# Gated cross-attention followed by a top-1 routed expert feed-forward layer

A Trainium2 kernel in raw Bass, and a series of changes to it. Each change is traced through the code, then its result is given.

The sizes are D = 256, I = 512, E = 8 and T = 16 token tiles of 128 tokens, handled as PAIRS = 8 pairs. In the first phase each pair passes through staggered stages on all engines: layer norm, attention scores, softmax, readout into `row`, a second norm and router logits, while the gate and up weights are split into `w_hi` and `w_lo`. Finished rows are stored to `rows_by_token`, token slots are computed, and the second phase then gathers 23 tiles by expert, runs the feed-forward matmuls and scatters the results. `one.close()` frees the first-phase buffers, so `w_dn` and later buffers reuse their bytes, with `w_dn` starting where `row` starts. Counting semaphores order the work across engines and queues, including the sync queue's `load_down` transfers into bytes that first-phase buffers have left.

## The inputs

The reference program's inputs, by name, type and shape:

~~~text
x: float32 [32, 64, 256]
ctx_2048: float32 [32, 64, 256]
mask_BxS2_bk0: bool [32, 64]
g_xattn: float32 [1]
g_ffn: float32 [1]
L0_ffn_router_w: float32 [256, 8]
L0_ffn_gate_w: float32 [8, 256, 512]
L0_ffn_up_w: float32 [8, 256, 512]
L0_ffn_down_w: float32 [8, 512, 256]
~~~

## The kernel

This version passes the check below.

~~~python
from contextlib import ExitStack
import concourse.bass as bass
from concourse import mybir
from concourse.alu_op_type import AluOpType as ALU
F32 = mybir.dt.float32
F32R = mybir.dt.float32r
BF16 = mybir.dt.bfloat16
F16 = mybir.dt.float16
I32 = mybir.dt.int32
U8 = mybir.dt.uint8
ACT = mybir.ActivationFunctionType
AX = mybir.AxisListType
P = 128
NEG = -1e30
EPS = 1e-5
class Steps:
    def __init__(self, engine, sem):
        self.engine, self.sem, self.base, self.n = engine, sem, 0, 0
    def done(self, instruction, apart=None):
        instruction.then_inc(self.sem, 1)
        self.n += 1
        if apart:
            return apart(self.engine, (self.sem, self.base + self.n))
        self.engine.wait_ge(self.sem, self.base + self.n)
    def mark(self, instruction):
        instruction.then_inc(self.sem, 1)
        self.n += 1
        return self.base + self.n
    def enter(self, i, per_turn):
        self.start, self.base, self.n = self.base + self.n, self.base + self.n + i * per_turn, 0
    def leave(self, turns, per_turn):
        assert self.n == per_turn, (self.n, per_turn)
        self.base, self.n = self.start + turns * per_turn, 0
def apart_after(met):
    def apart(engine, *waits):
        waits = [(s, v if isinstance(v, int) else engine.to_reg(v)) for s, v in waits]
        engine.wait_ge(met, 1)
        for s, v in waits:
            wait(engine, s, v)
    return apart
class At:
    def __init__(self, i, of, c):
        self.i, self.of, self.c = i, of, c
    def __add__(self, d):
        return At(self.i, self.of, self.c + d)
    def __sub__(self, d):
        return At(self.i, self.of, self.c - d)
    @property
    def n(self):
        return self.c if self.i is None else self.i * self.of + self.c
    def slot(self, ring):
        return self.c % ring
    def use(self, ring):
        return self.c // ring if self.i is None else self.i * (self.of // ring) + self.c // ring
def wait(engine, sem, value):
    if not isinstance(value, int) or value > 0:
        engine.wait_ge(sem, value)
def gated_block(nc, x, ctx, mask, g_xattn, g_ffn, router_w, gate_w, up_w, down_w, out):
    B, S, D = x.shape
    E, _, I = gate_w.shape
    TOK = B * S
    T = TOK // P
    PAIRS = T // 2
    KD, KI = D // P, I // P
    SLOTS = (TOK - E) // P + E
    SL = SLOTS + 1
    COLS = D + 4
    WM = KD * I
    WDN = KI * D
    SCALE = 1.0 / float(D) ** 0.5
    x_v = x.rearrange("b s d -> (b s) d").rearrange("(t p) d -> p t d", p=P)
    ctx_v = ctx.rearrange("b s d -> (b s) d").rearrange("(t p) d -> p t d", p=P)
    out_v = out.rearrange("b s d -> (b s) d")
    mask_v = mask.rearrange("(t b) m -> b t m", b=2)
    table = nc.dram_tensor("rows_by_token", [TOK, COLS], F32).ap()
    table_v = table.rearrange("(t p) c -> p t c", p=P)
    def gate_up(w, e):
        return w[bass.ds(e, 1), :, :].rearrange("a (k p) n -> p (a k) n", p=P)
    with ExitStack() as stack:
        def sb(name, shape, dt=F32, on=stack):
            return on.enter_context(nc.sbuf_tensor(name, shape, dt))
        def pb(name, on, shape=(P, 512)):
            return on.enter_context(nc.psum_tensor(name, list(shape), F32))
        def sem(name):
            return stack.enter_context(nc.semaphore(name))
        w_hi = sb("w_hi", [P, E * 2 * WM], F32R)
        w_lo = sb("w_lo", [P, E * 2 * WM], F32R)
        ident = sb("ident", [P, P])
        xg = sb("xg", [P, 4, COLS])
        slot_idx = sb("slot_idx", [P, SL], I32)
        gather_now = sb("gather_now", [P, 4], I32)
        scatter_now = sb("scatter_now", [P, 2], I32)
        tile_expert = sb("tile_expert", [1, SL], I32)
        stage = sb("stage", [P, 2, 2, WM])
        ones_b = sb("ones_b", [P, P], BF16)
        tri_b = sb("tri_b", [P, P], BF16)
        onehot = sb("onehot", [P, E, T], BF16)
        tanhs = sb("tanhs", [P, 2])
        ones8 = sb("ones8", [P, E])
        rev8 = sb("rev8", [P, E])
        keep = sb("keep", [P, E, T])
        tok_m = sb("tok_m", [P, T])
        iota_p = sb("iota_p", [P, P], F16)
        iota_sl = sb("iota_sl", [P, SL])
        thr = sb("thr", [P, T])
        route = sb("route", [P, T, E])
        best = sb("best", [P, T])
        one = ExitStack()
        a = lambda name, shape, dt=F32: sb(name, shape, dt, one)
        row = a("row", [P, T, COLS])
        bias = a("bias", [2, T, P], BF16)
        any2 = a("any2", [2, T], BF16)
        batch_of = a("batch_of", [2, P], BF16)
        gates = a("gates", [P, 2])
        coef_x = a("coef_x", [P, T])
        bn1 = a("bn1", [P, 2, 6])
        mv1 = a("mv1", [P, 2, 2])
        ve1 = a("ve1", [P, 2])
        rs1 = a("rs1", [P, 2])
        rmax = a("rmax", [P, 2])
        nmax = a("nmax", [P, 2])
        rsum = a("rsum", [P, 2])
        ctx_sb = a("ctx_sb", [P, 2, 2, D])
        xn = a("xn", [P, 2, D])
        xnT = a("xnT", [P, KD, 2 * P])
        ctxT = a("ctxT", [P, KD, 2 * P])
        probs = a("probs", [P, 2, P])
        probsT = a("probsT", [P, 2, P])
        x2n = a("x2n", [P, 2, D])
        x2nT = a("x2nT", [P, KD, 2 * P])
        router = a("router", [P, KD, E])
        bn2 = a("bn2", [P, 2, 6])
        mv2 = a("mv2", [P, 2, 2])
        ve2 = a("ve2", [P, 2])
        minus_half = a("minus_half", [P, 2])
        cs = a("cs", [P, 2])
        ez = a("ez", [P, 2, E])
        sig = a("sig", [P, 2, E])
        top = a("top", [P, 2])
        mask2 = x2nT[0:2, :, :].rearrange("b k t -> b (k t)").bitcast(U8).rearrange("b (t m) -> b t m", t=T)
        mask_words = x2nT[0:2, :, :].bitcast(I32)
        ps_x = pb("ps_x", one, (P, KD, 2 * P))
        ps_c = pb("ps_c", one, (P, KD, 2 * P))
        ps_s = pb("ps_s", one)
        ps_p = pb("ps_p", one)
        ps_r = pb("ps_r", one, (P, 2, D))
        ps_x2 = pb("ps_x2", one, (P, KD, 2 * P))
        ps_l = pb("ps_l", one, (P, 2, 256))
        ps_b = pb("ps_b", one)
        one.close()
        w_dn = sb("w_dn", [P, E * WDN])
        fx = sb("fx", [P, D])
        fxT_hi = sb("fxT_hi", [P, KD, P], F32R)
        fxT_lo = sb("fxT_lo", [P, KD, P], F32R)
        sil = sb("sil", [P, I])
        h = sb("h", [P, I])
        hT = sb("hT", [P, KI, P])
        yo = sb("yo", [P, 2, D])
        upto = sb("upto", [P, E, T])
        rank = sb("rank", [P, E, T])
        over = sb("over", [P, E, T])
        ntile = sb("ntile", [P, E])
        tend = sb("tend", [P, E])
        tstart = sb("tstart", [P, E])
        pos = sb("pos", [P, T])
        pos_i = sb("pos_i", [P, T], I32)
        pos_a = sb("pos_a", [P, T], I32)
        a_of = sb("a_of", [P, T])
        b_of = sb("b_of", [P, T])
        a_val = sb("a_val", [P, T, SL], F16)
        b_hot = sb("b_hot", [P, T, P], F16)
        past = sb("past", [1, SL, E])
        past_n = sb("past_n", [1, SL])
        pf_g = pb("pf_g", stack)
        pf_u = pb("pf_u", stack)
        pf_x = pb("pf_x", stack, (P, KD, P))
        pf_h = pb("pf_h", stack, (P, KI, P))
        pf_y = pb("pf_y", stack)
        x_in = [sem(f"x_in{s}") for s in range(2)]
        ctx_in = [sem(f"ctx_in{s}") for s in range(2)]
        small_in = sem("small_in")
        mask_in = sem("mask_in")
        gate_in = [sem(f"gate_in{s}") for s in range(2)]
        up_in = [sem(f"up_in{s}") for s in range(2)]
        down_in = sem("down_in")
        row_out = [sem(f"row_out{s}") for s in range(2)]
        gathered = [sem(f"gathered{s}") for s in range(4)]
        stored = [sem(f"stored{s}") for s in range(2)]
        mask_clear = sem("mask_clear")
        keep_ready = sem("keep_ready")
        const_ready = sem("const_ready")
        bias_ready = sem("bias_ready")
        any_ready = sem("any_ready")
        tanh_ready = sem("tanh_ready")
        valid_ready = sem("valid_ready")
        (scores_ready, negmax_ready, exp_done, pT_done, pT_ready, readout_done, x2_done,
         var1_ready, rstd1_ready, xn_ready, xT_done, xnT_ready, cT_done, ctxT_ready,
         var2_ready, rstd2_ready, x2n_ready, x2T_done, x2nT_ready, logits_done,
         expz_done, route_ready, whi_ready, wlo_ready) = [sem(n) for n in (
            "scores_ready", "negmax_ready", "exp_done", "pT_done", "pT_ready", "readout_done",
            "x2_done", "var1_ready", "rstd1_ready", "xn_ready", "xT_done", "xnT_ready", "cT_done",
            "ctxT_ready", "var2_ready", "rstd2_ready", "x2n_ready", "x2T_done", "x2nT_ready",
            "logits_done", "expz_done", "route_ready", "whi_ready",
            "wlo_ready")]
        nb2_ready = sem("nb2_ready")
        cs_ready = sem("cs_ready")
        onehot_ready = sem("onehot_ready")
        counts_done, hot_ready, slots_done, idx_ready, expert_ready = [
            sem(n) for n in ("counts_done", "hot_ready", "slots_done",
                             "idx_ready", "expert_ready")]
        (g_done, u_done, silu_done, h_ready, hT_done, hT_ready, down_done, y_ready, fx_ready,
         fxT_done, xhi_ready, xlo_ready, idx_copied) = [sem(n) for n in (
            "g_done", "u_done", "silu_done", "h_ready", "hT_done", "hT_ready", "down_done",
            "y_ready", "fx_ready", "fxT_done", "xhi_ready", "xlo_ready", "idx_copied")]
        sidx_copied = sem("sidx_copied")
        dve_steps, act_steps, pool_steps = sem("dve_steps"), sem("act_steps"), sem("pool_steps")
        apart = apart_after(const_ready)
        block = stack.enter_context(nc.Block())
        DEPTH = 3
        TURNS = (PAIRS - DEPTH) // 2
        FTURNS = (SLOTS - 3) // 4
        def pairs(engine, body, steps=None, per_turn=0):
            for k in range(DEPTH):
                body(At(None, 0, k))
            with engine.Fori(0, TURNS) as i:
                if steps:
                    steps.enter(i, per_turn)
                for u in range(2):
                    body(At(i, 2, DEPTH + u))
            if steps:
                steps.leave(TURNS, per_turn)
            for k in range(DEPTH + 2 * TURNS, PAIRS + DEPTH):
                body(At(None, 0, k))
        def at_stage(k, d):
            return k.i is not None or 0 <= k.c - d < PAIRS
        def tiles(engine, body):
            body(At(None, 0, 0))
            with engine.Fori(0, FTURNS) as i:
                for u in range(4):
                    body(At(i, 4, 1 + u))
            for j in range(1 + 4 * FTURNS, SLOTS):
                body(At(None, 0, j))
        def last(j):
            return j.i is None and j.c == SLOTS - 1
        @block.sync
        def _(sp):
            def load_x(k):
                wait(sp, x_in[k.slot(2)], 16 * k.use(2))
                sp.dma_start(row[:, bass.ds(k.n * 2, 2), 0:D], x_v[:, bass.ds(k.n * 2, 2), :]).then_inc(x_in[k.slot(2)], 16)
            def load_ctx(k):
                wait(sp, readout_done, (k - 1).n)
                sp.dma_start(ctx_sb[:, k.slot(2), :, :], ctx_v[:, bass.ds(k.n * 2, 2), :]).then_inc(ctx_in[k.slot(2)], 16)
            def load_matrix(k, m):
                wait(sp, wlo_ready, 2 * (k - 2).n + m + 1)
                s = stage[:, k.slot(2), m, :].rearrange("p (k n) -> p k n", k=KD)
                sp.dma_start(s, gate_up((gate_w, up_w)[m], k.n)).then_inc((gate_in, up_in)[m][k.slot(2)], 16)
            def store_rows(k):
                sp.wait_ge(route_ready, (k + 1).n)
                wait(sp, row_out[k.slot(2)], 16 * k.use(2))
                sp.dma_start(table_v[:, bass.ds(k.n * 2, 2), :], row[:, bass.ds(k.n * 2, 2), :]).then_inc(row_out[k.slot(2)], 16)
            first = At(None, 0, 0)
            load_x(first)
            load_ctx(first)
            sp.wait_ge(mask_clear, 1)
            for b in range(2):
                sp.dma_start(mask2[b:b + 1, :, b * S:(b + 1) * S], mask_v[b:b + 1, :, :]).then_inc(mask_in, 16)
            sp.dma_start(gates[:, 0:1], g_xattn.partition_broadcast(P)).then_inc(small_in, 16)
            sp.dma_start(gates[:, 1:2], g_ffn.partition_broadcast(P)).then_inc(small_in, 16)
            load_x(first + 1)
            load_ctx(first + 1)
            load_matrix(first, 0)
            sp.dma_start(router[:, :, :], router_w.rearrange("(k p) e -> p k e", p=P)).then_inc(small_in, 16)
            load_matrix(first, 1)
            def turn(k):
                if k.i is not None or k.c + 2 < PAIRS:
                    load_x(k + 2)
                if k.i is not None or k.c + 1 < PAIRS:
                    load_matrix(k + 1, 0)
                    if k.i is not None or k.c > 0:
                        load_ctx(k + 1)
                    load_matrix(k + 1, 1)
                if at_stage(k, 3):
                    store_rows(k - 3)
            def load_down(e):
                sp.dma_start(w_dn[:, e * WDN:(e + 1) * WDN].rearrange("p (k n) -> p k n", k=KI),
                             down_w[e, :, :].rearrange("(k p) n -> p k n", p=P)).then_inc(down_in, 16)
            for c in range(DEPTH):
                turn(At(None, 0, c))
            turns = (PAIRS - 2 - DEPTH) // 2
            with sp.Fori(0, turns) as i:
                for u in range(2):
                    turn(At(i, 2, DEPTH + u))
            for c in range(DEPTH + 2 * turns, PAIRS + DEPTH):
                turn(At(None, 0, c))
                if c in (PAIRS - 1, PAIRS + 1):
                    pairs_out = (4, 6)[c > PAIRS]
                    for s in range(2):
                        sp.wait_ge(row_out[s], 16 * (pairs_out // 2))
                    for e in ((0, 1), (2,))[c > PAIRS]:
                        load_down(e)
                if c == PAIRS:
                    sp.wait_ge(readout_done, PAIRS)
                    for e in range(5, E):
                        load_down(e)
            for s in range(2):
                sp.wait_ge(row_out[s], 16 * (PAIRS // 2))
            for e in (3, 4):
                load_down(e)
        @block.gpsimd
        def _(pool):
            steps = Steps(pool, pool_steps)
            pool.memset(mask_words, 0).then_inc(mask_clear, 1)
            pool.memset(ident[:, :], 0.0)
            pool.memset(ones_b[:, :], 1.0)
            pool.memset(tri_b[:, :], 1.0)
            pool.memset(batch_of[:, :], 1.0)
            pool.memset(minus_half[:, :], -0.5)
            steps.done(pool.memset(ones8[:, :], 1.0))
            pool.affine_select(out=ident[:, :], in_=ident[:, :], compare_op=ALU.not_equal, fill=1.0,
                               base=0, pattern=[[-1, P]], channel_multiplier=1)
            pool.affine_select(out=tri_b[:, :], in_=tri_b[:, :], compare_op=ALU.is_gt, fill=0.0,
                               base=0, pattern=[[1, P]], channel_multiplier=-1)
            steps.done(pool.affine_select(out=batch_of[:, :], in_=batch_of[:, :], compare_op=ALU.is_ge, fill=0.0,
                                          base=0, pattern=[[1, P]], channel_multiplier=-S))
            pool.affine_select(out=batch_of[:, :], in_=batch_of[:, :], compare_op=ALU.is_ge, fill=0.0,
                               base=S - 1, pattern=[[-1, P]], channel_multiplier=S)
            loose = dict(allow_small_or_imprecise_dtypes=True)
            pool.iota(rev8[:, :], [[-1, E]], base=E, channel_multiplier=0, **loose).then_inc(const_ready, 1)
            steps.done(pool.memset(keep[:, :, :], 1.0))
            pool.affine_select(out=keep[:, :, :], in_=keep[:, :, :], compare_op=ALU.not_equal, fill=0.0,
                               base=0, pattern=[[0, E], [1, T]], channel_multiplier=0)
            pool.iota(thr[:, :], [[P, T]], base=0, channel_multiplier=0, **loose)
            pool.iota(iota_sl[:, :], [[1, SL]], base=0, channel_multiplier=0, **loose)
            pool.iota(iota_p[:, :], [[1, P]], base=0, channel_multiplier=0, **loose)
            pool.memset(xg[:, :, :], 0.0)
            pool.iota(tok_m[:, :], [[P, T]], base=-TOK, channel_multiplier=1, **loose).then_inc(keep_ready, 1)
            def split_lo(k, m):
                apart(pool, (whi_ready, 2 * k.n + m + 1))
                at = bass.ds(k.n * (2 * WM) + m * WM, WM)
                pool.tensor_tensor(w_lo[:, at], stage[:, k.slot(2), m, :], w_hi[:, at].bitcast(F32),
                                   ALU.subtract).then_inc(wlo_ready, 1)
            pool.wait_ge(const_ready, 1)
            def turn(k):
                r = k - 2
                if at_stage(k, 2):
                    apart(pool, (var2_ready, (r + 1).n))
                    pool.tensor_tensor(row[:, bass.ds(r.n * 2, 2), D], ve2[:, :], minus_half[:, :],
                                       ALU.pow).then_inc(rstd2_ready, 1)
                if at_stage(k, 0):
                    pool.wait_ge(var1_ready, (k + 1).n)
                    wait(pool, xn_ready, k.n)
                    pool.tensor_tensor(rs1[:, :], ve1[:, :], minus_half[:, :], ALU.pow).then_inc(rstd1_ready, 1)
                if at_stage(k, 1):
                    split_lo(k - 1, 0)
                    split_lo(k - 1, 1)
            pairs(pool, turn)
            def index_of(j, now, copied, count):
                if j.i is None:
                    return slot_idx[:, j.c:j.c + 1]
                pool.tensor_copy(now, slot_idx[:, bass.ds(j.n, 1)]).then_inc(copied, 1)
                apart(pool, (copied, count))
                return now
            def gather(j):
                s = j.slot(4)
                apart(pool, (y_ready, (j - 3).n))
                at = index_of(j, gather_now[:, s:s + 1], idx_copied, (j - 3).n)
                pool.indirect_dma_start(
                    xg[:, s, :], None, table, bass.IndirectOffsetOnAxis(ap=at, axis=0),
                    bounds_check=TOK - 1, oob_is_err=False).then_inc(gathered[s], 16)
            def scatter(j):
                s = j.slot(2)
                apart(pool, (y_ready, (j + 1).n), (stored[s], 16 * j.use(2)))
                at = index_of(j, scatter_now[:, s:s + 1], sidx_copied, (j + 1).n)
                pool.indirect_dma_start(
                    out_v, bass.IndirectOffsetOnAxis(ap=at, axis=0),
                    yo[:, s, :], None, bounds_check=TOK - 1, oob_is_err=False).then_inc(stored[s], 16)
            for s in range(2):
                pool.wait_ge(row_out[s], 16 * (PAIRS // 2))
            pool.wait_ge(idx_ready, 1)
            for c in range(3):
                gather(At(None, 0, c))
            def turn_f(j):
                if j.i is not None or j.c + 3 < SLOTS:
                    gather(j + 3)
                if j.i is not None or j.c > 0:
                    scatter(j - 1)
            turn_f(At(None, 0, 0))
            turns = (SLOTS - 4) // 4
            with pool.Fori(0, turns) as i:
                for u in range(4):
                    turn_f(At(i, 4, 1 + u))
            for j in range(1 + 4 * turns, SLOTS):
                turn_f(At(None, 0, j))
            scatter(At(None, 0, SLOTS - 1))
            for s in range(2):
                pool.wait_ge(stored[s], 16 * ((SLOTS + 1 - s) // 2))
        @block.scalar
        def _(act):
            act.wait_ge(small_in, 48)
            act.activation(tanhs[:, :], gates[:, :], ACT.Tanh).then_inc(tanh_ready, 1)
            def split_hi(k, m):
                act.wait_ge((gate_in, up_in)[m][k.slot(2)], 16 * (k.use(2) + 1))
                at = bass.ds(k.n * (2 * WM) + m * WM, WM)
                act.activation(w_hi[:, at], stage[:, k.slot(2), m, :], ACT.Copy).then_inc(whi_ready, 1)
            def turn(k):
                n, r, m = k - 1, k - 2, k - 3
                if at_stage(k, 1):
                    act.wait_ge(negmax_ready, (n + 1).n)
                    wait(act, pT_done, n.n)
                    wait(act, cs_ready, n.n)
                    for t in range(2):
                        e = act.activation(probs[:, t, :], ps_s[:, t * P:(t + 1) * P], ACT.Exp, bias=nmax[:, t:t + 1],
                                           scale=SCALE, accum_out=rsum[:, t:t + 1])
                    e.then_inc(exp_done, 1)
                if at_stage(k, 3):
                    act.wait_ge(logits_done, (m + 1).n)
                    wait(act, route_ready, m.n)
                    act.activation(ez[:, :, :], ps_l[:, :, 0:E], ACT.Exp, scale=-1.0).then_inc(expz_done, 1)
                if at_stage(k, 1):
                    act.wait_ge(pT_done, (n + 1).n)
                    wait(act, readout_done, n.n)
                    act.activation(probsT[:, :, :], ps_p[:, 0:2 * P].rearrange("p (t m) -> p t m", t=2),
                                   ACT.Copy).then_inc(pT_ready, 1)
                if at_stage(k, 0):
                    act.wait_ge(cT_done, (k + 1).n)
                    wait(act, scores_ready, k.n)
                    act.activation(ctxT[:, :, :], ps_c[:, :, :], ACT.Copy).then_inc(ctxT_ready, 1)
                if at_stage(k, 2):
                    act.wait_ge(nb2_ready, (r + 1).n)
                    wait(act, x2T_done, r.n)
                    for t in range(2):
                        q = row[:, bass.ds(r.n * 2 + t, 1), :].rearrange("p a c -> p (a c)")
                        i = act.activation(x2n[:, t, :], q[:, 0:D], ACT.Identity, bias=q[:, D + 1:D + 2],
                                           scale=q[:, D:D + 1])
                    i.then_inc(x2n_ready, 1)
                if at_stage(k, 0):
                    act.wait_ge(xT_done, (k + 1).n)
                    act.activation(xnT[:, :, :], ps_x[:, :, :], ACT.Copy).then_inc(xnT_ready, 1)
                if at_stage(k, 2):
                    act.wait_ge(x2T_done, (r + 1).n)
                    wait(act, logits_done, r.n)
                    act.activation(x2nT[:, :, :], ps_x2[:, :, :], ACT.Copy).then_inc(x2nT_ready, 1)
                if at_stage(k, 0):
                    split_hi(k, 0)
                    split_hi(k, 1)
            pairs(act, turn)
            def x_hi(j):
                act.wait_ge(fxT_done, (j + 1).n)
                wait(act, u_done, j.n)
                wait(act, xlo_ready, j.n)
                act.activation(fxT_hi[:, :, :], pf_x[:, :, :], ACT.Copy).then_inc(xhi_ready, 1)
            x_hi(At(None, 0, 0))
            def tile(j):
                act.wait_ge(g_done, (j + 1).n)
                wait(act, h_ready, j.n)
                act.activation(sil[:, :], pf_g[:, :], ACT.Silu).then_inc(silu_done, 1)
                if not last(j):
                    x_hi(j + 1)
                act.wait_ge(hT_done, (j + 1).n)
                wait(act, down_done, j.n)
                act.activation(hT[:, :, :], pf_h[:, :, :], ACT.Copy).then_inc(hT_ready, 1)
            tiles(act, tile)
        @block.vector
        def _(dve):
            steps = Steps(dve, dve_steps)
            done = steps.done
            def ln_stats(k, bn, mv, ve, ready):
                for t in range(2):
                    i = dve.bn_stats(bn[:, t, :], row[:, bass.ds(k.n * 2 + t, 1), 0:D].rearrange("p a c -> p (a c)"))
                done(i, apart)
                for t in range(2):
                    i = dve.bn_aggr(mv[:, t, :], bn[:, t, :])
                done(i)
                dve.tensor_scalar(ve[:, :], mv[:, :, 1], EPS, None, ALU.add).then_inc(ready, 1)
            def turn(k):
                n, r, m = k - 1, k - 2, k - 3
                if at_stage(k, 0):
                    dve.wait_ge(x_in[k.slot(2)], 16 * (k.use(2) + 1))
                    ln_stats(k, bn1, mv1, ve1, var1_ready)
                if k.i is None and k.c == 0:
                    dve.wait_ge(mask_in, 32)
                    dve.tensor_scalar(bias[:, :, :], mask2[:, :, :], 1.0, -NEG, ALU.subtract,
                                      ALU.mult).then_inc(bias_ready, 1)
                if k.i is None and k.c == 1:
                    dve.wait_ge(valid_ready, 1)
                    dve.wait_ge(tanh_ready, 1)
                    done(dve.tensor_scalar(coef_x[:, :], ps_b[:, 0:T], tanhs[:, 0:1], None, ALU.mult))
                if at_stage(k, 1):
                    dve.wait_ge(exp_done, (n + 1).n)
                    done(dve.reciprocal(cs[:, :], rsum[:, :]))
                    dve.tensor_tensor(cs[:, :], cs[:, :], coef_x[:, bass.ds(n.n * 2, 2)], ALU.mult).then_inc(cs_ready, 1)
                if at_stage(k, 2):
                    q = row[:, bass.ds(r.n * 2, 2), :]
                    dve.wait_ge(rstd2_ready, (r + 1).n)
                    dve.scalar_tensor_tensor(q[:, :, D + 1], mv2[:, :, 0], -1.0, q[:, :, D], ALU.mult,
                                             ALU.mult).then_inc(nb2_ready, 1)
                if at_stage(k, 0):
                    dve.wait_ge(rstd1_ready, (k + 1).n)
                    wait(dve, xT_done, k.n)
                    for t in range(2):
                        i = dve.tensor_scalar(xn[:, t, :], row[:, bass.ds(k.n * 2 + t, 1), 0:D].rearrange("p a c -> p (a c)"),
                                              mv1[:, t, 0:1], rs1[:, t:t + 1], ALU.subtract, ALU.mult)
                    i.then_inc(xn_ready, 1)
                if k.i is None and k.c == 0:
                    dve.tensor_reduce(any2[:, :], mask2[:, :, :], axis=AX.X, op=ALU.max).then_inc(any_ready, 1)
                if at_stage(k, 1):
                    dve.wait_ge(cs_ready, (n + 1).n)
                    dve.wait_ge(readout_done, (n + 1).n)
                    for t in range(2):
                        q = row[:, bass.ds(n.n * 2 + t, 1), 0:D].rearrange("p a c -> p (a c)")
                        i = dve.scalar_tensor_tensor(q, ps_r[:, t, :], cs[:, t:t + 1], q, ALU.mult, ALU.add)
                    i.then_inc(x2_done, 1)
                    apart(dve, (x2_done, (n + 1).n))
                    ln_stats(n, bn2, mv2, ve2, var2_ready)
                if at_stage(k, 0):
                    dve.wait_ge(scores_ready, (k + 1).n)
                    done(dve.tensor_reduce(rmax[:, :], ps_s[:, 0:2 * P].rearrange("p (t m) -> p t m", t=2),
                                           axis=AX.X, op=ALU.max))
                    dve.tensor_scalar(nmax[:, :], rmax[:, :], -SCALE, None, ALU.mult).then_inc(negmax_ready, 1)
                if at_stage(k, 3):
                    mt = bass.ds(m.n * 2, 2)
                    dve.wait_ge(expz_done, (m + 1).n)
                    done(dve.tensor_scalar(sig[:, :, :], ez[:, :, :], 1.0, None, ALU.add))
                    done(dve.reciprocal(sig[:, :, :], sig[:, :, :]))
                    done(dve.tensor_reduce(top[:, :], sig[:, :, :], axis=AX.X, op=ALU.max))
                    dve.tensor_copy(route[:, mt, :], sig[:, :, :])
                    dve.tensor_scalar(row[:, mt, D + 2], top[:, :], tanhs[:, 1:2], None, ALU.mult).then_inc(route_ready, 1)
            done(dve.memset(row[:, :, D + 3], 0.0))
            dve.wait_ge(const_ready, 1)
            pairs(dve, turn, steps, 2 * (2 + 1 + 2 + 1 + 3))
            tokens = lambda z: z[:, :].unsqueeze(2).to_broadcast([P, T, E])
            numbers = rev8[:, :].unsqueeze(1).to_broadcast([P, T, E])
            dve.wait_ge(route_ready, PAIRS)
            done(dve.tensor_reduce(best[:, :], route[:, :, :], axis=AX.X, op=ALU.max))
            done(dve.tensor_tensor(route[:, :, :], route[:, :, :], tokens(best), ALU.is_equal))
            done(dve.tensor_tensor(route[:, :, :], route[:, :, :], numbers, ALU.mult))
            dve.wait_ge(route_ready, PAIRS)
            done(dve.tensor_reduce(best[:, :], route[:, :, :], axis=AX.X, op=ALU.max))
            dve.tensor_tensor(onehot[:, :, :].rearrange("p e t -> p t e"), numbers, tokens(best),
                              ALU.is_equal).then_inc(onehot_ready, 1)
            dve.wait_ge(counts_done, 1)
            dve.wait_ge(keep_ready, 1)
            flat = lambda z: z[:, :, :].rearrange("p e t -> p (e t)")
            counts = ps_x[:, 0, 0:E * T]
            mark, met = steps.mark, lambda *steps_: [dve.wait_ge(dve_steps, v) for v in steps_]
            done(dve.tensor_tensor_scan(flat(upto), flat(keep), counts, 0.0, ALU.mult, ALU.add))
            over_at = mark(dve.tensor_tensor(over[:, :, :], upto[:, :, T - 1:T].to_broadcast([P, E, T]),
                                             thr[:, :].unsqueeze(1).to_broadcast([P, E, T]), ALU.is_gt))
            rank_at = mark(dve.tensor_tensor(flat(rank), flat(upto), counts, ALU.subtract))
            met(over_at)
            ntile_at = mark(dve.tensor_reduce(ntile[:, :], over[:, :, :], axis=AX.X, op=ALU.add))
            met(rank_at)
            rank_at = mark(dve.tensor_tensor(flat(rank), flat(rank), ps_c[:, 0, 0:E * T], ALU.add))
            met(ntile_at)
            done(dve.tensor_tensor_scan(tend[:, :], ones8[:, :], ntile[:, :], 0.0, ALU.mult, ALU.add))
            done(dve.tensor_tensor(tstart[:, :], tend[:, :], ntile[:, :], ALU.subtract))
            rank_at = mark(dve.scalar_tensor_tensor(rank[:, :, :], tstart[:, :].unsqueeze(2).to_broadcast([P, E, T]),
                                                    float(P), rank[:, :, :], ALU.mult, ALU.add))
            past_at = mark(dve.tensor_tensor(past[:, :, :], iota_sl[0:1, :].unsqueeze(2).to_broadcast([1, SL, E]),
                                             tend[0:1, :].unsqueeze(1).to_broadcast([1, SL, E]), ALU.is_ge))
            met(rank_at)
            rank_at = mark(dve.tensor_tensor(rank[:, :, :], rank[:, :, :], onehot[:, :, :], ALU.mult))
            met(past_at)
            past_at = mark(dve.tensor_reduce(past_n[:, :], past[:, :, :], axis=AX.X, op=ALU.add))
            met(rank_at)
            pos_at = mark(dve.tensor_reduce(pos[:, :], rank[:, :, :].rearrange("p e t -> p t e"), axis=AX.X, op=ALU.add))
            met(past_at)
            dve.tensor_scalar(tile_expert[:, :], past_n[:, :], float(E - 1), None, ALU.min).then_inc(expert_ready, 1)
            met(pos_at)
            done(dve.tensor_copy(pos_i[:, :], pos[:, :]))
            shift = P.bit_length() - 1
            done(dve.tensor_scalar(pos_a[:, :], pos_i[:, :], shift, None, ALU.logical_shift_right))
            dve.tensor_copy(a_of[:, :], pos_a[:, :])
            done(dve.scalar_tensor_tensor(b_of[:, :], pos_a[:, :], -float(P), pos[:, :], ALU.mult, ALU.add))
            for t in range(T):
                dve.tensor_scalar(b_hot[:, t, :], iota_p[:, :], b_of[:, t:t + 1], None, ALU.is_equal)
                dve.tensor_scalar(a_val[:, t, :], iota_sl[:, :], a_of[:, t:t + 1], tok_m[:, t:t + 1],
                                  ALU.is_equal, ALU.mult).then_inc(hot_ready, 1)
            dve.wait_ge(slots_done, 1)
            dve.tensor_scalar(slot_idx[:, :], ps_s[:, 0:SL], float(TOK), None, ALU.add).then_inc(idx_ready, 1)
            def normalised(j):
                dve.wait_ge(gathered[j.slot(4)], 16 * (j.use(4) + 1))
                wait(dve, fxT_done, j.n)
                r = xg[:, j.slot(4), :]
                dve.tensor_scalar(fx[:, :], r[:, 0:D], r[:, D:D + 1], r[:, D + 1:D + 2],
                                  ALU.mult, ALU.add).then_inc(fx_ready, 1)
            def x_lo(j):
                dve.wait_ge(xhi_ready, (j + 1).n)
                wait(dve, u_done, j.n)
                dve.tensor_tensor(fxT_lo[:, :, :], pf_x[:, :, :], fxT_hi[:, :, :].bitcast(F32),
                                  ALU.subtract).then_inc(xlo_ready, 1)
            def output(j):
                dve.wait_ge(down_done, (j + 1).n)
                wait(dve, stored[j.slot(2)], 16 * j.use(2))
                r = xg[:, j.slot(4), :]
                dve.scalar_tensor_tensor(yo[:, j.slot(2), :], pf_y[:, 0:D], r[:, D + 2:D + 3], r[:, 0:D],
                                         ALU.mult, ALU.add).then_inc(y_ready, 1)
            first = At(None, 0, 0)
            normalised(first)
            x_lo(first)
            normalised(first + 1)
            def tile(j):
                dve.wait_ge(silu_done, (j + 1).n)
                dve.wait_ge(u_done, (j + 1).n)
                wait(dve, hT_done, j.n)
                dve.tensor_tensor(h[:, :], sil[:, :], pf_u[:, :], ALU.mult).then_inc(h_ready, 1)
                if not last(j):
                    x_lo(j + 1)
                if j.i is not None or j.c > 0:
                    output(j - 1)
                if not last(j) and not last(j + 1):
                    normalised(j + 2)
            tiles(dve, tile)
            output(At(None, 0, SLOTS - 1))
        @block.tensor
        def _(pe):
            pe.wait_ge(const_ready, 1)
            def transposes(dst, src):
                for t in range(2):
                    for k in range(KD):
                        i = pe.transpose(dst[:, k, t * P:(t + 1) * P], src(t, slice(k * P, (k + 1) * P)), ident[:, :])
                return i
            def turn(k):
                n, r = k - 1, k - 2
                if at_stage(k, 1):
                    pe.wait_ge(exp_done, (n + 1).n)
                    wait(pe, pT_ready, n.n)
                    for t in range(2):
                        i = pe.transpose(ps_p[:, t * P:(t + 1) * P], probs[:, t, :], ident[:, :])
                    i.then_inc(pT_done, 1)
                if at_stage(k, 0):
                    pe.wait_ge(ctx_in[k.slot(2)], 16 * (k.use(2) + 1))
                    wait(pe, ctxT_ready, k.n)
                    transposes(ps_c, lambda t, c: ctx_sb[:, k.slot(2), t, c]).then_inc(cT_done, 1)
                if at_stage(k, 1):
                    pe.wait_ge(pT_ready, (n + 1).n)
                    wait(pe, x2_done, n.n)
                    for t in range(2):
                        i = pe.matmul(ps_r[:, t, :], probsT[:, t, :], ctx_sb[:, n.slot(2), t, :], start=True, stop=True)
                    i.then_inc(readout_done, 1)
                if at_stage(k, 0):
                    pe.wait_ge(xn_ready, (k + 1).n)
                    wait(pe, xnT_ready, k.n)
                    transposes(ps_x, lambda t, c: xn[:, t, c]).then_inc(xT_done, 1)
                if at_stage(k, 2):
                    pe.wait_ge(x2n_ready, (r + 1).n)
                    wait(pe, x2nT_ready, r.n)
                    transposes(ps_x2, lambda t, c: x2n[:, t, c]).then_inc(x2T_done, 1)
                if at_stage(k, 0):
                    pe.wait_ge(xnT_ready, (k + 1).n)
                    pe.wait_ge(ctxT_ready, (k + 1).n)
                    wait(pe, exp_done, k.n)
                    if k.i is None and k.c == 0:
                        pe.wait_ge(bias_ready, 1)
                    for t in range(2):
                        o = ps_s[:, t * P:(t + 1) * P]
                        for kd in range(KD):
                            pe.matmul(o, xnT[:, kd, t * P:(t + 1) * P], ctxT[:, kd, t * P:(t + 1) * P],
                                      start=(kd == 0), stop=False)
                        i = pe.matmul(o, batch_of[:, :], bias[:, bass.ds(k.n * 2 + t, 1), :].rearrange("b t m -> b (t m)"),
                                      start=False, stop=True)
                    i.then_inc(scores_ready, 1)
                if k.i is None and k.c == 0:
                    pe.wait_ge(any_ready, 1)
                    pe.matmul(ps_b[:, 0:T], batch_of[:, :], any2[:, :], start=True, stop=True).then_inc(valid_ready, 1)
                if at_stage(k, 2):
                    pe.wait_ge(x2nT_ready, (r + 1).n)
                    wait(pe, expz_done, r.n)
                    if k.i is None and k.c == 2:
                        pe.wait_ge(small_in, 48)
                    for t in range(2):
                        for kd in range(KD):
                            i = pe.matmul(ps_l[:, t, 0:E], x2nT[:, kd, t * P:(t + 1) * P], router[:, kd, :],
                                          start=(kd == 0), stop=(kd == KD - 1))
                    i.then_inc(logits_done, 1)
            pairs(pe, turn)
            pe.wait_ge(onehot_ready, 1)
            oh = onehot[:, :, :].rearrange("p e t -> p (e t)")
            pe.matmul(ps_x[:, 0, 0:E * T], ones_b[:, :], oh, start=True, stop=True)
            pe.matmul(ps_c[:, 0, 0:E * T], tri_b[:, :], oh, start=True, stop=True).then_inc(counts_done, 1)
            for t in range(T):
                pe.wait_ge(hot_ready, t + 1)
                i = pe.matmul(ps_s[:, 0:SL], b_hot[:, t, :], a_val[:, t, :], start=(t == 0), stop=(t == T - 1))
            i.then_inc(slots_done, 1)
            def x_t(j):
                pe.wait_ge(fx_ready, (j + 1).n)
                wait(pe, xlo_ready, j.n)
                for k in range(KD):
                    i = pe.transpose(pf_x[:, k, :], fx[:, k * P:(k + 1) * P], ident[:, :])
                i.then_inc(fxT_done, 1)
            def half(bank, e, m, ready):
                for k in range(KD):
                    at = bass.ds(e * (2 * WM) + (m * WM + k * I), I)
                    pe.matmul(bank[:, :], fxT_hi[:, k, :], w_hi[:, at], start=(k == 0), stop=False)
                    pe.matmul(bank[:, :], fxT_hi[:, k, :], w_lo[:, at], start=False, stop=False)
                    i = pe.matmul(bank[:, :], fxT_lo[:, k, :], w_hi[:, at], start=False, stop=(k == KD - 1))
                i.then_inc(ready, 1)
            def expert(j):
                return pe.value_load(tile_expert[0:1, bass.ds(j.n, 1)], min_val=0, max_val=E - 1)
            def down(j):
                e = expert(j)
                apart(pe, (hT_ready, (j + 1).n), (y_ready, j.n))
                for k in range(KI):
                    i = pe.matmul(pf_y[:, 0:D], hT[:, k, :], w_dn[:, bass.ds(e * WDN + k * D, D)],
                                  start=(k == 0), stop=(k == KI - 1))
                i.then_inc(down_done, 1)
            pe.wait_ge(expert_ready, 1)
            x_t(At(None, 0, 0))
            def tile(j):
                e = expert(j)
                apart(pe, (xlo_ready, (j + 1).n))
                wait(pe, silu_done, j.n)
                half(pf_g, e, 0, g_done)
                wait(pe, h_ready, j.n)
                half(pf_u, e, 1, u_done)
                if not last(j):
                    x_t(j + 1)
                if j.i is not None or j.c > 0:
                    down(j - 1)
                pe.wait_ge(h_ready, (j + 1).n)
                wait(pe, hT_ready, j.n)
                for k in range(KI):
                    i = pe.transpose(pf_h[:, k, :], h[:, k * P:(k + 1) * P], ident[:, :])
                i.then_inc(hT_done, 1)
                if j.i is None and j.c == 0:
                    pe.wait_ge(down_in, 16 * E)
            tiles(pe, tile)
            down(At(None, 0, SLOTS - 1))
_INS = ["x", "ctx_2048", "mask_BxS2_bk0", "g_xattn", "g_ffn", "L0_ffn_router_w", "L0_ffn_gate_w",
        "L0_ffn_up_w", "L0_ffn_down_w"]
def kernel(**inputs):
    import numpy as np
    import concourse.bacc as bacc
    from concourse.bass_utils import run_bass_kernel_spmd
    nc = bacc.Bacc("TRN2", target_bir_lowering=False, num_devices=1)
    arrays, args = {}, []
    for name in _INS:
        v = np.ascontiguousarray(inputs[name])
        arrays[f"in_{name}"] = v
        args.append(nc.dram_tensor(f"in_{name}", v.shape, mybir.dt.from_np(v.dtype), kind="ExternalInput").ap())
    out = nc.dram_tensor("out", inputs["x"].shape, F32, kind="ExternalOutput").ap()
    gated_block(nc, *args, out)
    r = run_bass_kernel_spmd(nc, [arrays], core_ids=[0])
    return r.results[0]["out"]
~~~

## The check

Each version is built for the chip and then run in the instruction-level simulator with its race detector on. The run must end, and the outputs must be finite and agree with the reference within bounds. A version can fail by a data race (a PSUM bank conflict among them), a semaphore race, a deadlock, NaN or inf, wrong values, a read of memory that it has not written, or a refusal by the build. The simulator fills memory that was never written with NaN and refuses most reads of bytes that still belong to an earlier tile.

## Change 1, to the kernel above

~~~diff
--- before.py
+++ after.py
@@ -300,12 +300,11 @@
                         load_down(e)
                 if c == PAIRS:
                     sp.wait_ge(readout_done, PAIRS)
-                    for e in range(5, E):
+                    for e in range(E // 2, E):
                         load_down(e)
             for s in range(2):
                 sp.wait_ge(row_out[s], 16 * (PAIRS // 2))
-            for e in (3, 4):
-                load_down(e)
+            load_down(3)
         @block.gpsimd
         def _(pool):
             steps = Steps(pool, pool_steps)
~~~

The `w_dn` load for expert 4 moves from the end of the sync queue to the group issued once `readout_done` reaches `PAIRS`, leaving only expert 3 behind the final `row_out` waits. Two things are to be checked: whether expert 4's slice of `w_dn` shares no bytes with `row`, and whether every other buffer under that slice has had its last access when `readout_done` reaches `PAIRS`.

`row` is the first buffer on `one`, and `w_dn` is the first allocated after `one.close()`, so both start at the same byte. `row` holds 16 × 260 = 4,160 floats per partition, and expert 4's slice is floats 4,096 to 5,119. They share columns 196 to 259 of token tile 15, part of pair 7.

Before the load the sync queue has waited for `route_ready` at 6, through `store_rows` of pair 5, and for `readout_done` at 8. The first ends the vector engine's turn 8. Turn 9 opens with `dve.scalar_tensor_tensor(q[:, :, D + 1], mv2[:, :, 0], -1.0, q[:, :, D], ALU.mult,` for pair 7, which reads column 256 of tile 15 after `rstd2_ready` reaches 8. Neither wait covers that read.

The rest of the slice lies under `bias`, floats 4,160 to 5,183. Its last reader is pair 7's score matmul in turn 7. The Trainium skill's TensorE page says matmuls complete in program order, so the readout in turn 8 closes that place. The load races with the read of `row`.

Verdict: it fails with a data race.

Result: the version failed with a data race.

~~~text
RaceCondition: Single-core race (core 0)
WRITE(w_dn) without proper synchronization with prior op READ(row) which is DVE instruction #186, but this WRITE is only synchronized with DVE instructions through #185. The current op is SDMA packets on HWDGE queue of SP (qSPDynamicHW) engines 0,1,2,3,4,5,6,7,8,9,10,11,12,13,14,15 (#45 on engine 0).
Prior Instruction I-1369 : DVE TensorScalarPtr wait:S[rstd2_ready]>=8 out=[dt.float32@row_set+3897:[[4160, 128], [260, 2]]] in=[dt.float32@mv2_set:[[4, 128], [2, 2]], -1, dt.float32@row_set+3896:[[4160, 128], [260, 2]]] op0=AluOpType.mult reverse0=False op1=AluOpType.mult reverse1=False apply_transpose=False is_tensor_scalar_addr=False is_scalar_tensor_tensor=True is_tensor_tensor_scan=False negate_second_output=False  update:S[nb2_ready]++1
[cut]
~~~

## Change 2, to the kernel above

~~~diff
--- before.py
+++ after.py
@@ -67,6 +67,7 @@
     COLS = D + 4
     WM = KD * I
     WDN = KI * D
+    OWN = 5
     SCALE = 1.0 / float(D) ** 0.5
     x_v = x.rearrange("b s d -> (b s) d").rearrange("(t p) d -> p t d", p=P)
     ctx_v = ctx.rearrange("b s d -> (b s) d").rearrange("(t p) d -> p t d", p=P)
@@ -108,11 +109,21 @@
         one = ExitStack()
         a = lambda name, shape, dt=F32: sb(name, shape, dt, one)
         row = a("row", [P, T, COLS])
+        x2n = a("x2n", [P, 2, D])
+        x2nT = a("x2nT", [P, KD, 2 * P])
+        router = a("router", [P, KD, E])
+        bn2 = a("bn2", [P, 2, 6])
+        mv2 = a("mv2", [P, 2, 2])
+        ve2 = a("ve2", [P, 2])
+        ez = a("ez", [P, 2, E])
+        sig = a("sig", [P, 2, E])
+        top = a("top", [P, 2])
         bias = a("bias", [2, T, P], BF16)
         any2 = a("any2", [2, T], BF16)
         batch_of = a("batch_of", [2, P], BF16)
         gates = a("gates", [P, 2])
         coef_x = a("coef_x", [P, T])
+        minus_half = a("minus_half", [P, 2])
         bn1 = a("bn1", [P, 2, 6])
         mv1 = a("mv1", [P, 2, 2])
         ve1 = a("ve1", [P, 2])
@@ -120,23 +131,13 @@
         rmax = a("rmax", [P, 2])
         nmax = a("nmax", [P, 2])
         rsum = a("rsum", [P, 2])
+        cs = a("cs", [P, 2])
         ctx_sb = a("ctx_sb", [P, 2, 2, D])
         xn = a("xn", [P, 2, D])
         xnT = a("xnT", [P, KD, 2 * P])
         ctxT = a("ctxT", [P, KD, 2 * P])
         probs = a("probs", [P, 2, P])
         probsT = a("probsT", [P, 2, P])
-        x2n = a("x2n", [P, 2, D])
-        x2nT = a("x2nT", [P, KD, 2 * P])
-        router = a("router", [P, KD, E])
-        bn2 = a("bn2", [P, 2, 6])
-        mv2 = a("mv2", [P, 2, 2])
-        ve2 = a("ve2", [P, 2])
-        minus_half = a("minus_half", [P, 2])
-        cs = a("cs", [P, 2])
-        ez = a("ez", [P, 2, E])
-        sig = a("sig", [P, 2, E])
-        top = a("top", [P, 2])
         mask2 = x2nT[0:2, :, :].rearrange("b k t -> b (k t)").bitcast(U8).rearrange("b (t m) -> b t m", t=T)
         mask_words = x2nT[0:2, :, :].bitcast(I32)
         ps_x = pb("ps_x", one, (P, KD, 2 * P))
@@ -148,7 +149,6 @@
         ps_l = pb("ps_l", one, (P, 2, 256))
         ps_b = pb("ps_b", one)
         one.close()
-        w_dn = sb("w_dn", [P, E * WDN])
         fx = sb("fx", [P, D])
         fxT_hi = sb("fxT_hi", [P, KD, P], F32R)
         fxT_lo = sb("fxT_lo", [P, KD, P], F32R)
@@ -171,6 +171,7 @@
         b_hot = sb("b_hot", [P, T, P], F16)
         past = sb("past", [1, SL, E])
         past_n = sb("past_n", [1, SL])
+        w_dn = sb("w_dn", [P, E * WDN])
         pf_g = pb("pf_g", stack)
         pf_u = pb("pf_u", stack)
         pf_x = pb("pf_x", stack, (P, KD, P))
@@ -292,20 +293,15 @@
                     turn(At(i, 2, DEPTH + u))
             for c in range(DEPTH + 2 * turns, PAIRS + DEPTH):
                 turn(At(None, 0, c))
-                if c in (PAIRS - 1, PAIRS + 1):
-                    pairs_out = (4, 6)[c > PAIRS]
-                    for s in range(2):
-                        sp.wait_ge(row_out[s], 16 * (pairs_out // 2))
-                    for e in ((0, 1), (2,))[c > PAIRS]:
+                if c == PAIRS - 2:
+                    for e in range(OWN, E):
                         load_down(e)
                 if c == PAIRS:
                     sp.wait_ge(readout_done, PAIRS)
-                    for e in range(5, E):
+                    for e in range(1, OWN):
                         load_down(e)
-            for s in range(2):
-                sp.wait_ge(row_out[s], 16 * (PAIRS // 2))
-            for e in (3, 4):
-                load_down(e)
+            sp.wait_ge(logits_done, PAIRS)
+            load_down(0)
         @block.gpsimd
         def _(pool):
             steps = Steps(pool, pool_steps)
~~~

The first-phase buffers are reordered, `w_dn` is allocated after the other second-phase buffers, and its loads are regrouped under new waits. Two things are to be checked: whether `cs` and `minus_half` have had their last reads before any `load_down` issued at `readout_done` overwrites them, and whether the `store_rows` transfers have finished reading `row` before the vector engine writes `upto`, `rank` and `b_hot`.

In floats from the start of `row`, the second-phase buffers ahead of `w_dn` fill 4,736, so expert 1's slice is 5,760 to 6,783. The buffers ahead of `minus_half` total 6,366, and `cs` starts 28 later; padding to 32 B leaves both inside that slice. The load follows `route_ready` at 6, from `store_rows` of pair 5, and `readout_done` at 8. The first comes after the vector engine's own wait for `x2_done` at 8, so `cs` is finished.

`minus_half` is read again in Pool's turn 9, by `pool.tensor_tensor(row[:, bass.ds(r.n * 2, 2), D], ve2[:, :], minus_half[:, :],` for pair 7. That read needs `var2_ready` at 8, which comes after pair 7's readout. Both sync waits can pass before it, so the load races with it.

`upto`, `rank` and `b_hot` start at 2,816, 2,944 and 3,496, under tiles 10 to 15 of `row`. The vector engine waits there on `counts_done` and `keep_ready`, while the stores signal `row_out`. This second fault is met later, since those writes need `route_ready` at 8.

Verdict: it fails with a data race.

Result: the version failed with a data race.

~~~text
RaceCondition: Single-core race (core 0)
WRITE(w_dn) without proper synchronization with prior op READ(minus_half) which is Pool instruction #56, but this WRITE is only synchronized with Pool instructions through #53. The current op is SDMA packets on HWDGE queue of SP (qSPDynamicHW) engines 0,1,2,3,4,5,6,7,8,9,10,11,12,13,14,15 (#46 on engine 0).
Prior Instruction I-331 :  PL TensorTensor wait:S[var2_ready]>=8 out=[dt.float32@row_set+3896:[[4160, 128], [260, 2]]] in=[dt.float32@ve2_set:[[2, 128], [1, 2]], dt.float32@minus_half_set:[[2, 128], [1, 2]]] op=AluOpType.pow  update:S[rstd2_ready]++1
[cut]
~~~

## Change 3, to the kernel above

~~~diff
--- before.py
+++ after.py
@@ -300,12 +300,11 @@
                         load_down(e)
                 if c == PAIRS:
                     sp.wait_ge(readout_done, PAIRS)
-                    for e in range(5, E):
+                    for e in range(E // 2, E):
                         load_down(e)
             for s in range(2):
                 sp.wait_ge(row_out[s], 16 * (PAIRS // 2))
-            for e in (3, 4):
-                load_down(e)
+            load_down(3)
         @block.gpsimd
         def _(pool):
             steps = Steps(pool, pool_steps)
@@ -363,16 +362,18 @@
             def gather(j):
                 s = j.slot(4)
                 apart(pool, (y_ready, (j - 3).n))
-                at = index_of(j, gather_now[:, s:s + 1], idx_copied, (j - 3).n)
+                pool.tensor_copy(gather_now[:, s:s + 1], slot_idx[:, bass.ds(j.n, 1)]).then_inc(idx_copied, 1)
+                apart(pool, (idx_copied, (j + 1).n))
                 pool.indirect_dma_start(
-                    xg[:, s, :], None, table, bass.IndirectOffsetOnAxis(ap=at, axis=0),
+                    xg[:, s, :], None, table, bass.IndirectOffsetOnAxis(ap=gather_now[:, s:s + 1], axis=0),
                     bounds_check=TOK - 1, oob_is_err=False).then_inc(gathered[s], 16)
             def scatter(j):
                 s = j.slot(2)
                 apart(pool, (y_ready, (j + 1).n), (stored[s], 16 * j.use(2)))
-                at = index_of(j, scatter_now[:, s:s + 1], sidx_copied, (j + 1).n)
+                pool.tensor_copy(scatter_now[:, s:s + 1], slot_idx[:, bass.ds(j.n, 1)]).then_inc(sidx_copied, 1)
+                apart(pool, (sidx_copied, (j + 1).n))
                 pool.indirect_dma_start(
-                    out_v, bass.IndirectOffsetOnAxis(ap=at, axis=0),
+                    out_v, bass.IndirectOffsetOnAxis(ap=scatter_now[:, s:s + 1], axis=0),
                     yo[:, s, :], None, bounds_check=TOK - 1, oob_is_err=False).then_inc(stored[s], 16)
             for s in range(2):
                 pool.wait_ge(row_out[s], 16 * (PAIRS // 2))
~~~

Expert 4's `w_dn` load moves into the group behind `readout_done`, and every `gather` and `scatter` now copies its index column from `slot_idx` first. Two things are to be checked: whether expert 4's slice of `w_dn` shares no bytes with `row` tiles still in use at that point, and whether the `idx_copied` and `sidx_copied` waits count every copy up to the current one.

`E // 2` is 4, so the group behind `sp.wait_ge(readout_done, PAIRS)` begins with expert 4, floats 4,096 to 5,119 of `w_dn`. `w_dn` starts at the byte where `row` started, and tile 15 of `row` is floats 3,900 to 4,159. The shared part is columns 196 to 259 of that tile, with column D among them.

Pair 7's readout is followed by its residual add, its statistics, `var2_ready` at 8, Pool's write of column D and `rstd2_ready` at 8. Only then does the vector engine's turn 9 read column D to write `q[:, :, D + 1]`. The sync queue holds `route_ready` at 6, which ends turn 8, and `readout_done` at 8. Neither follows that read, so the weights can land on tile 15 first.

`gather` and `scatter` each run for j = 0 to 22 in ascending order, with one copy and one increment per call, on `idx_copied` and `sidx_copied` respectively. A wait for `(j + 1).n` counts every copy so far, so this place holds. The race on `row` decides.

Verdict: it fails with a data race.

Result: the version failed with a data race.

~~~text
RaceCondition: Single-core race (core 0)
WRITE(w_dn) without proper synchronization with prior op READ(row) which is DVE instruction #186, but this WRITE is only synchronized with DVE instructions through #185. The current op is SDMA packets on HWDGE queue of SP (qSPDynamicHW) engines 0,1,2,3,4,5,6,7,8,9,10,11,12,13,14,15 (#45 on engine 0).
Prior Instruction I-1413 : DVE TensorScalarPtr wait:S[rstd2_ready]>=8 out=[dt.float32@row_set+3897:[[4160, 128], [260, 2]]] in=[dt.float32@mv2_set:[[4, 128], [2, 2]], -1, dt.float32@row_set+3896:[[4160, 128], [260, 2]]] op0=AluOpType.mult reverse0=False op1=AluOpType.mult reverse1=False apply_transpose=False is_tensor_scalar_addr=False is_scalar_tensor_tensor=True is_tensor_tensor_scan=False negate_second_output=False  update:S[nb2_ready]++1
[cut]
~~~

## Change 4, to the kernel above

~~~diff
--- before.py
+++ after.py
@@ -363,16 +363,18 @@
             def gather(j):
                 s = j.slot(4)
                 apart(pool, (y_ready, (j - 3).n))
-                at = index_of(j, gather_now[:, s:s + 1], idx_copied, (j - 3).n)
+                pool.tensor_copy(gather_now[:, s:s + 1], slot_idx[:, bass.ds(j.n, 1)]).then_inc(idx_copied, 1)
+                apart(pool, (idx_copied, (j + 1).n))
                 pool.indirect_dma_start(
-                    xg[:, s, :], None, table, bass.IndirectOffsetOnAxis(ap=at, axis=0),
+                    xg[:, s, :], None, table, bass.IndirectOffsetOnAxis(ap=gather_now[:, s:s + 1], axis=0),
                     bounds_check=TOK - 1, oob_is_err=False).then_inc(gathered[s], 16)
             def scatter(j):
                 s = j.slot(2)
                 apart(pool, (y_ready, (j + 1).n), (stored[s], 16 * j.use(2)))
-                at = index_of(j, scatter_now[:, s:s + 1], sidx_copied, (j + 1).n)
+                pool.tensor_copy(scatter_now[:, s:s + 1], slot_idx[:, bass.ds(j.n, 1)]).then_inc(sidx_copied, 1)
+                apart(pool, (sidx_copied, (j + 1).n))
                 pool.indirect_dma_start(
-                    out_v, bass.IndirectOffsetOnAxis(ap=at, axis=0),
+                    out_v, bass.IndirectOffsetOnAxis(ap=scatter_now[:, s:s + 1], axis=0),
                     yo[:, s, :], None, bounds_check=TOK - 1, oob_is_err=False).then_inc(stored[s], 16)
             for s in range(2):
                 pool.wait_ge(row_out[s], 16 * (PAIRS // 2))
~~~

Every `gather` and `scatter`, inside the loop or outside it, now copies its index column from `slot_idx` into `gather_now` or `scatter_now` and uses that copy. Two things are to be checked: whether `idx_copied` and `sidx_copied` equal `j + 1` exactly when copy `j` is complete, and whether each reused column is rewritten only after the indirect transfer that last read it has finished.

`gather` is called for j = 0, 1 and 2, then as `gather(j + 3)` up to 22, in ascending order. Each call makes one copy with one increment of `idx_copied`, so the count after copy j is j + 1. Pool waits for that value before it can issue the next copy, so no later copy can supply it. `scatter` runs j = 0 to 22 in the same pattern on `sidx_copied`. The Trainium skill's GPSIMD page says consecutive Pool instructions are no barrier between its cores; the wait on the copy's semaphore is what orders the copy before the transfer.

Column j % 4 of `gather_now` was last read by gather j - 4. Before the copy, `apart(pool, (y_ready, (j - 3).n))` waits for the output of tile j - 4, which the vector engine computes after `normalised` has waited for that gather's full 16 on `gathered`. For j up to 3 the column is fresh. Column j % 2 of `scatter_now` was last read by scatter j - 2, and `stored[s]` at `16 * j.use(2)` counts every earlier scatter on that slot as complete.

Verdict: it passes the check.

Result: the version passed the check.
